# A change to a kernel

A Trainium2 kernel in raw Bass. Each change is traced through the code before it is run; then its result is given, and at the end why.

## The inputs

From the reference program:

~~~python
kernel_name = 'mk_adaln_d2_jaxref_r8_42ce68'
~~~

The reference program's inputs, by name, type and shape:

~~~text
L0_attn_x: float32 [2, 1024, 128]
L0_attn_W_rvk: float32 [384, 128]
L0_attn_W_out: float32 [128, 128]
L0_attn_time_decay: float32 [128]
L0_attn_time_first: float32 [128]
L0_ffn_Wr: float32 [128, 8]
L0_ffn_br: float32 [8]
L0_ffn_W1: float32 [8, 128, 512]
L0_ffn_b1: float32 [8, 512]
L0_ffn_W2: float32 [8, 512, 128]
L0_ffn_b2: float32 [8, 128]
L0_c: float32 [2, 128]
L0_wmod: float32 [128, 768]
L1_attn_time_maa_x: float32 [1, 1, 128]
L1_attn_time_maa_w: float32 [1, 1, 128]
L1_attn_time_maa_k: float32 [1, 1, 128]
L1_attn_time_maa_v: float32 [1, 1, 128]
L1_attn_time_maa_r: float32 [1, 1, 128]
L1_attn_time_maa_g: float32 [1, 1, 128]
L1_attn_maa_w1: float32 [128, 160]
L1_attn_maa_w2: float32 [5, 32, 128]
L1_attn_time_decay: float32 [1, 1, 128]
L1_attn_td_w1: float32 [128, 64]
L1_attn_td_w2: float32 [64, 128]
L1_attn_u: float32 [16, 8]
L1_attn_Wr: float32 [128, 128]
L1_attn_Wk: float32 [128, 128]
L1_attn_Wv: float32 [128, 128]
L1_attn_Wg: float32 [128, 128]
L1_attn_Wo: float32 [128, 128]
L1_attn_ln_g: float32 [128]
L1_attn_ln_b: float32 [128]
L1_ffn_W1: float32 [8, 512, 128]
L1_ffn_W2: float32 [8, 128, 512]
L1_ffn_Wr: float32 [8, 128]
L1_c: float32 [2, 128]
L1_wmod: float32 [128, 768]
~~~

## The kernel

This version passes the check below. Parts that the changes do not touch are left out, as marked.

~~~python
from contextlib import ExitStack
import numpy as np
import concourse.bass as bass
from concourse import mybir
F32 = mybir.dt.float32
F32R = mybir.dt.float32r
I32 = mybir.dt.int32
ALU = mybir.AluOpType
ACT = mybir.ActivationFunctionType
AX_X = mybir.AxisListType.X
P = 128
NB = 2
T = 1024
N = NB * T
BLK = 512
NBLK = N // BLK
BPB = T // BLK
NT = T // P
NE = 8
FH = 512
NC = FH // P
HALVES = 2 * NB
# ... lines 23 to 30 stand in the diff
EMIX = 32
EDEC = 64
# ... lines 33 to 43 left out
SLOTS = BPB * HK
KVR_PAIR = ((0, 1, 3), (2, 0, 1))
TABLE = ("gelu_and_others", "silu_and_others")
EXP = ("natural_log_exp_and_others", "exp_and_others")
LOG = "natural_log_exp_and_others"
# ... lines 49 to 74 stand in the diff
    for _ in parts:
        pass
def merged(order, **streams):
    for parts in streams.values():
        next(parts, None)
    for item in order.split():
        for _ in range(int(item[1:] or 1)):
            next(streams[item[0]], None)
    for parts in streams.values():
        run(parts)
def woven(*stages):
    due = [[next(parts), parts] for parts in stages]
    while due:
        first = min(due, key=lambda d: d[0])
        yield first[0]
        first[0] = next(first[1], None)
# ... lines 91 to 95 left out
def program(nc, x_d, wrvk_d, wout0_d, cols_d, wmod_d, wp_d, b1_d, b2_d, br_d, wr_d,
            maaw1_d, maaw2_d, tdw1_d, tdw2_d, wproj_d, const_d, out_d, gate_d):
    h_rows = [nc.dram_tensor(f"h_rows{h}", (T, P), F32, kind="Internal").ap() for h in range(HALVES)]
    y_rows = [nc.dram_tensor(f"y_rows{h}", (TOPK * T, P), F32, kind="Internal").ap() for h in range(HALVES)]
    with ExitStack() as ctx:
        def sb(name, shape, dt=F32):
            return ctx.enter_context(nc.sbuf_tensor(name, shape, dt))
        def sem(name):
            return ctx.enter_context(nc.semaphore(name))
        x = sb("x", [P, N])
        H = sb("H", [P, NB, T + 1])
        w_ring = sb("w_ring", [P, WR, 2 * FH])
        xg = sb("xg", [P, XG, P])
        xs = sb("xs", [P, 2, GRP * P])
        hid = sb("hid", [P, HID, NC * P])
        ys = sb("ys", [P, YR, P])
        htok = sb("htok", [P, NT, P])
        v_hi = sb("v_hi", [P, T], F32R)
        v_lo = sb("v_lo", [P, T], F32R)
        sel = sb("sel", [P, HK, P], F32R)
# ... lines 116 to 122 left out
        cond = sb("cond", [P, 2 * NB])
        one_c = sb("one_c", [P, 2, 2, NB])
# ... lines 125 to 131 stand in the diff
        maaw2 = sb("maaw2", [P, P])
        maaw2g = sb("maaw2g", [EMIX, P])
# ... lines 134 to 137 left out
        ident = consts[:, 9, :]
# ... lines 139 to 146 left out
        pidx = sb("pidx", [P, 1])
# ... lines 148 to 160 left out
        who = sb("who", [P, 2, NQ])
        inblk = sb("inblk", [P, TOPK * NT, 2, NQ])
        ohq = sb("ohq", [P, TOPK * NT, NQ])
        skip = sb("skip", [P, NQ])
        expert = sb("expert", [P, 2, NQ], I32)
        dest = sb("dest", [P, 2, NQ], I32)
# ... lines 167 to 173 stand in the diff
        def blk(ap, i):
            return ap[:, i * BLK:(i + 1) * BLK]
        def view(width):
            a = arena[:, at[0]:at[0] + width]
            at[0] += width
# ... lines 179 to 182 left out
        A0 = []
# ... lines 184 to 187 left out
        at[0] = ln_end
        late = {k: view(T) for k in ("xx", "mixA", "mixB", "td1", "xf0", "xf1")}
        inrow = [arena[:, 2 * T * b:2 * T * (b + 1)].rearrange("p (i j) -> p i j", j=P) for b in range(NB)]
        yt = view(TOPK * T).rearrange("p (k t n) -> p k t n", k=TOPK, n=P)
        A1 = [{k: view(T) for k in ("K", "R", "V", "dec", "G")}]
# ... lines 193 to 197 left out
        kv = [blk(mixA[0], i) for i in range(2)]
        prod = [blk(mixB[0], 0), blk(mixB[0], 1), blk(td1[0], 0)]
        S = [view(BLK + 1), view(BLK + 1)]
        PP = ctx.enter_context(nc.psum_tensor("PP", [P, 8, BLK], F32))
        def per_batch(name):
            return [sem(f"{name}{b}") for b in range(NB)]
        s_x = [sem(f"x_loaded{i}") for i in range(NBLK)]
        s_cols, s_small, s_mod_in = sem("cols_loaded"), sem("small_loaded"), sem("mod_loaded")
        s_a0w, s_a1w = sem("attn0_weights_loaded"), sem("attn1_weights_loaded")
        s_const, s_set = sem("consts_loaded"), sem("constants_set")
        s_silu, s_modps, s_mod = sem("cond_silu"), sem("mod_products"), sem("mod_ready")
        s_chain = sem("dve_chain")
        s_mean, s_xc, s_sq = per_batch("ln_mean"), per_batch("ln_centred"), per_batch("ln_squared")
        s_var, s_dg, s_rs = per_batch("ln_var"), per_batch("ln_inverse_on_diagonal"), per_batch("ln_inverse_spread")
        s_h = per_batch("ln_h")
# ... lines 213 to 219 stand in the diff
        s_logit, s_lev, s_lexp = sem("logits"), sem("logits_shifted"), sem("logits_exp")
        s_hps, s_htok, s_hrow = sem("h_turned"), sem("h_turned_copied"), sem("h_rows_stored")
        s_taken, s_rank, s_expert = sem("experts_taken"), sem("ranks_counted"), sem("block_experts")
        s_inrow, s_inv, s_idx = sem("slots_spread"), sem("slots_inverted"), sem("slot_indices")
        s_b1q, s_b2q = sem("block_bias1"), sem("block_bias2")
        s_w = [sem(f"expert_loaded{p}") for p in range(WR)]
        s_xg = [sem(f"rows_gathered{p}") for p in range(XG)]
# ... lines 227 to 233 stand in the diff
        s_ruk, s_q, s_y0 = sem("attn1_ruk"), sem("attn1_q"), sem("attn1_y0")
        s_vsp, s_vb, s_kv = sem("attn1_v_split"), sem("attn1_v_spread"), sem("attn1_kv")
        s_S, s_prod, s_yps, s_y = sem("attn1_state"), sem("attn1_r_state"), sem("attn1_y_added"), sem("attn1_y")
        s_gm, s_gc, s_gs, s_gv = sem("gn_mean"), sem("gn_centred"), sem("gn_squared"), sem("gn_var")
        s_ge, s_gr = sem("gn_inverse_expanded"), sem("gn_inverse_spread")
        s_yn, s_out1, s_done = sem("attn1_gated"), sem("attn1_out"), sem("out_stored")
        def h_blk(i):
            b, o = i // BPB, (i % BPB) * BLK
            return H[:, b, 1 + o:1 + o + BLK]
        def ln_bank(l, b, i):
# ... lines 244 to 249 stand in the diff
            return PP[:, 2 * i:2 * i + 2, :].rearrange("p a n -> p (a n)")
        block = ctx.enter_context(nc.Block())
        def job_bank(b, idx, i):
            return PP[:, (6 if b == 0 else 2 * (idx % 2)) + i, :]
        JOBS = [("mixA", "act"), ("mixB", "act"), ("Mw", "dve"), ("Mk", "dve"), ("td1", "act"), ("Mv", "dve"),
# ... lines 255 to 257 left out
        def read_count(b, idx, i):
            who = JOBS[idx][1]
            before = sum(r == who for _, r in JOBS[:idx])
            jobs = NACT if who == "act" else NDVE
            return (s_mxa if who == "act" else s_mxd), BPB * (jobs * b + before) + i + 1
# ... lines 263 to 271 stand in the diff
            for i in range(BPB):
                sp.dma_start(blk(x, i), blk(x_d, i)).then_inc(s_x[i], 16)
            sp.dma_start(H[:, :, 1:1 + 6 * P], wmod_d).then_inc(s_mod_in, 16)
            for i in range(BPB, NBLK):
                sp.dma_start(blk(x, i), blk(x_d, i)).then_inc(s_x[i], 16)
# ... lines 277 to 283 stand in the diff
            sp.dma_start(consts[:], const_d[:, HK:, :]).then_inc(s_const, 16)
            sp.dma_start(maaw1[:], maaw1_d).then_inc(s_a1w, 16)
            sp.dma_start(maaw2[:], maaw2_d[0:P, :]).then_inc(s_a1w, 16)
            sp.dma_start(maaw2g[:], maaw2_d[P:P + EMIX, :]).then_inc(s_a1w, 16)
            sp.dma_start(tdw1[:], tdw1_d).then_inc(s_a1w, 16)
# ... lines 289 to 296 left out
            def first_w(h):
                sp.wait_ge(s_expert, h + 1)
                for q in range(WR):
                    load_w(h, q)
            def rows_of_tokens(h):
                for p in range(YR):
# ... lines 303 to 310 stand in the diff
                    load_w(h, q)
                if h == 0:
                    first_w(h + 1)
                rows_of_tokens(h)
                if h in (1, 2):
                    first_w(h + 1)
            for i in range(NBLK):
                sp.wait_ge(s_xup[i // BPB], 3 * BPB + i % BPB + 1)
                sp.dma_start(blk(out_d, i), blk(x, i)).then_inc(s_done, 16)
            sp.wait_ge(s_done, 16 * NBLK)
        @block.gpsimd
# ... lines 322 to 327 stand in the diff
            pool.iota(tile0[:], [[0, NE], [1, NT]], 0, 0, allow_small_or_imprecise_dtypes=True).then_inc(s_set, 1)
            pool.iota(fills[:], [[P, NT]], 0, 0, allow_small_or_imprecise_dtypes=True).then_inc(s_set, 1)
            pool.iota(row1[:], [[P, TOPK * NT]], 1, 1, allow_small_or_imprecise_dtypes=True).then_inc(s_set, 1)
            pool.wait_ge(s_const, 32)
            pool.tensor_copy(sel[:], sel_raw).then_inc(s_set, 1)
# ... lines 333 to 347 left out
            def gathers():
                for h in range(HALVES):
                    for q in range(NQ):
                        yield
                        gather(h, q)
            def scatters():
                for h in range(HALVES):
# ... lines 355 to 395 stand in the diff
            def table(*sets):
                if loaded[0] not in sets:
                    act.preload_act_table_set(sets[0])
                    loaded[0] = sets[0]
# ... lines 400 to 410 left out
            def attn0(b):
                A = A0[b]
                def leave(n, func=ACT.Copy):
                    act.wait_ge(s_kvr[b], n + 1)
                    act.activation(A["KVR"[n]], pair(KVR_PAIR[b][n]), func).then_inc(s_ev0[b][n], 1)
                yield
# ... lines 417 to 436 stand in the diff
            def route(h):
                yield
                act.wait_ge(s_lev, h + 1)
                table(*EXP)
                act.activation(sm3[:, 1, :, :], sm3[:, 0, :, :], ACT.Exp).then_inc(s_lexp, 1)
# ... lines 442 to 449 left out
            def turned(h, g):
                n = NG * h + g
                last = in_group(g)[-1]
# ... lines 453 to 458 left out
            def hidden(h, q):
# ... lines 460 to 463 left out
                if h < NB:
# ... lines 465 to 467 left out
                    for c in range(NC):
                        part = slice(c * P, (c + 1) * P)
                        act.activation(hid[:, n % HID, part], PP[:, n % 2, part], ACT.Gelu,
                                       bias=b1q[:, h % 2, q, c:c + 1]).then_inc(s_hid, 1)
                else:
                    table(TABLE[1])
                    act.activation(hid[:, n % HID, :], PP[:, n % 2, :], ACT.Silu).then_inc(s_hid, NC)
            def weighted(h, q):
                n = NQ * h + q
                act.wait_ge(s_p2, n + 1)
                if q == 0:
# ... lines 479 to 485 stand in the diff
                    for g in range(NG):
                        yield
                        turned(h, g)
# ... lines 489 to 542 left out
            def batch(b):
                yield from layer_norm(0, b)
                yield from attn0(b)
                yield from layer_norm(1, b)
                yield from route(b)
                yield from layer_norm(2, b)
                yield from attn1_proj(b)
                yield from decay(b)
                yield from output_gate(b)
                yield from group_norm(b)
                yield from layer_norm(3, b)
                yield from route(NB + b)
            merged(ORDER["ACT"], a=batch(0), b=batch(1), t=all_turned(), h=all_hidden(), w=all_weighted())
        @block.tensor
        def _(pe):
            def modulation():
                yield
                pe.wait_ge(s_silu, 1)
                pe.wait_ge(s_mod_in, 16)
                for l in range(2):
                    for j in range(6):
                        at0 = (l * 6 + j) * NB
                        last = pe.matmul(PP[:, 0, at0:at0 + NB], H[:, l, 1 + j * P:1 + (j + 1) * P],
                                         cond[:, l * NB:(l + 1) * NB], start=True, stop=True)
                last.then_inc(s_modps, 1)
            def layer_norm(l, b):
# ... lines 569 to 585 left out
                for i in range(BPB):
                    pe.wait_ge(s_sq[b], k0 + i + 1)
                    for n in range(BLK // P):
                        last = pe.matmul(ln_bank(l, b, i)[:, n:n + 1], blk(sq[b], i)[:, n * P:(n + 1) * P],
# ... lines 590 to 595 left out
            def attn0(b):
                for n, at0 in enumerate((2 * P, P, 0)):
# ... lines 598 to 604 left out
                    for i in range(BPB):
                        last = pe.matmul(PP[:, 2 * KVR_PAIR[b][n] + i, :], wrvk[:, at0:at0 + P],
                                         h_blk(BPB * b + i), start=True, stop=True)
                    last.then_inc(s_kvr[b], 1)
            def attn0_out(b):
# ... lines 610 to 615 left out
                for i in range(BPB):
                    pe.matmul(side(i), wout0[:], blk(A0[b]["p"], i), start=True, stop=True).then_inc(s_out0[b], 1)
            def route(h):
                F, b = h // NB, h % NB
                yield
# ... lines 621 to 627 stand in the diff
                    pe.wait_ge(s_idx, 1)
                if h == NB:
                    pe.wait_ge(s_h[1], 3 * BPB)
                if h == NB + 1:
                    pe.wait_ge(s_idx, h)
                for n in range(NT):
                    last = pe.matmul(rest[:, n * NE:(n + 1) * NE], H[:, b, 1 + n * P:1 + (n + 1) * P], wr[:, F, :],
                                     start=True, stop=True)
                last.then_inc(s_logit, 1)
                for k in range(2):
# ... lines 638 to 642 left out
                    for n in range(4):
                        at = 1 + (4 * k + n) * P
                        last = pe.transpose(rest[:, n * P:(n + 1) * P], H[:, b, at:at + P], ident)
# ... lines 646 to 653 left out
                for k in range(2):
                    yield
                    pe.wait_ge(s_inrow, 2 * h + k + 1)
                    for n in range(NT):
                        i = NT * k + n
                        last = pe.matmul(rest[:, 0:2 * NQ], inrow[b][:, i, :], inblk[:, i].rearrange("p a q -> p (a q)"),
                                         start=(i == 0), stop=(i == TOPK * NT - 1))
                last.then_inc(s_inv, 1)
            def turned(h, g):
                n = NG * h + g
                if n:
                    pe.wait_ge(s_xs, n)
# ... lines 666 to 680 stand in the diff
                last.then_inc(s_p1, 1)
            def stage2(h, q):
# ... lines 683 to 693 stand in the diff
                                     start=(c == 0 and h >= NB), stop=(c == NC - 1))
                last.then_inc(s_p2, 1)
            def all_turned():
                for h in range(HALVES):
                    for g in range(NG):
                        yield
                        if h == 0 and g == 0:
                            pe.wait_ge(s_ev0[1][0], 1)
                        if h == NB and g == 0:
                            pe.wait_ge(s_h[1], 3 * BPB)
                        turned(h, g)
            def all_first():
                for h in range(HALVES):
                    for q in range(NQ):
                        yield
                        if h == 0 and q == 0:
                            pe.wait_ge(s_ev0[1][1], 1)
                        if h == NB and q == 0:
                            pe.wait_ge(s_mxa, BPB * NB * NACT)
                            pe.wait_ge(s_mxd, BPB * NB * NDVE)
                        stage1(h, q)
            def all_second():
                for h in range(HALVES):
                    for q in range(NQ):
                        yield
                        if h == 0 and q == 0:
# ... lines 720 to 738 stand in the diff
                    for i in range(BPB):
                        yield
                        if idx > b:
                            pe.wait_ge(*read_count(b, idx - 1 - b, i))
                        rows = P
                        if name in ("mixA", "mixB"):
                            pe.wait_ge(s_xmx, BPB * b + i + 1)
                            lhs, rows = (maaw1[:, 0:P], P) if name == "mixA" else (maaw1[:, P:5 * EMIX], EMIX)
# ... lines 747 to 755 left out
                        elif name == "td1":
                            pe.wait_ge(s_xf, BPB * 5 * b + i + 1)
                            lhs, src, rows = tdw1[:], xf[b][0], EDEC
# ... lines 759 to 766 left out
            def attn1_state(b):
                def bonus(i):
                    pe.wait_ge(s_ruk, BPB * b + i + 1)
                    if i:
                        pe.wait_ge(s_kv, SLOTS * b + HK * i)
# ... lines 772 to 784 stand in the diff
                    if i and j == 0:
                        pe.wait_ge(s_y, BPB * b + i)
                    pe.matmul(side(1), consts[:, j, :], prod[n % 3], start=(j == 0), stop=(j == HK - 1),
                              skip_group_check=True).then_inc(s_yps, 1)
# ... lines 789 to 794 left out
                def sums(i):
                    for j in range(HK):
                        yield (ST_BLOCK * i + ST_GATHER + j)
                        gather(i, j)
# ... lines 799 to 803 left out
            def group_norm(b):
# ... lines 805 to 811 left out
                for i in range(BPB):
                    pe.wait_ge(s_gs, BPB * b + i + 1)
                    for n in range(BLK // P):
                        last = pe.matmul(side(i)[:, n * heads:(n + 1) * heads], blk(yy[b], i)[:, n * P:(n + 1) * P],
# ... lines 816 to 818 left out
                for i in range(BPB):
                    pe.wait_ge(s_ge, BPB * b + i + 1)
                    for n in range(BLK // P):
                        last = pe.matmul(side(i)[:, n * P:(n + 1) * P], blk(yy[b], i)[:, n * P:(n + 1) * P], ident,
# ... lines 823 to 828 left out
            def batch(b):
                yield from layer_norm(0, b)
                yield from attn0(b)
                yield from attn0_out(b)
                yield from layer_norm(1, b)
                yield from route(b)
                yield from finish(b)
                yield from layer_norm(2, b)
                yield from attn1_proj(b)
                yield from attn1_state(b)
# ... lines 839 to 846 stand in the diff
            def link(ins):
                chain[0] += 1
                ins.then_inc(s_chain, 1)
                dve.wait_ge(s_chain, chain[0])
            def col(c):
                return cols[:, c:c + 1]
            def modulation():
                yield
                dve.wait_ge(s_modps, 1)
                link(dve.tensor_copy(mod[:].rearrange("p l j b -> p (l j b)"), PP[:, 0, 0:2 * 6 * NB]))
                for l in range(2):
                    sc, ga = mod[:, l, 1:6:3, :], mod[:, l, 2:6:3, :]
                    dve.tensor_scalar(one_c[:, l], sc, 1.0, None, ALU.add).then_inc(s_mod, 1)
                    link(dve.tensor_scalar(gate_sgn[:, l], ga, 0.0, 2.0, ALU.is_ge, ALU.mult))
                    link(dve.tensor_scalar(gate_sgn[:, l], gate_sgn[:, l], -1.0, None, ALU.add))
                    link(dve.tensor_tensor(gate_abs[:, l], gate_sgn[:, l], ga, ALU.mult))
                    dve.scalar_tensor_tensor(gate[:, l], gate_abs[:, l], GATE_FLOOR, gate_sgn[:, l], ALU.max,
                                             ALU.mult).then_inc(s_mod, 1)
                dve.wait_ge(s_silu, 2)
                link(dve.tensor_scalar(wdec[:], wdec[:], -1.0, None, ALU.mult))
# ... lines 867 to 873 stand in the diff
                v, y, w = at
# ... lines 875 to 879 left out
            def layer_norm(l, b):
# ... lines 881 to 898 left out
                for i in range(BPB):
# ... lines 900 to 905 left out
                    dve.tensor_scalar(h_blk(k), blk(xc[b], i), mod[:, L, 3 * half, b:b + 1], None, ALU.add).then_inc(s_h[b], 1)
# ... lines 907 to 913 stand in the diff
                prev = A["pp"][:, 0:T]
                dve.wait_ge(s_ev0[b][0], 1)
                dve.tensor_tensor_scan(A["pp"][:, 1:T + 1], wdec[:, 0:1].broadcast_to([P, T]), A["K"], NEG_BIG,
                                       ALU.add, ALU.max).then_inc(s_pp[b], 1)
# ... lines 918 to 971 stand in the diff
                    k = BPB * b + i
                    dve.wait_ge(s_out0[b], i + 1)
                    dve.scalar_tensor_tensor(blk(x, k), side(i), gate[:, 0, 0, b:b + 1], blk(x, k),
                                             ALU.mult, ALU.add).then_inc(s_xup[b], 1)
            def over_experts(k):
                return small[:, k, :].unsqueeze(2).broadcast_to([P, NT, NE])
            def route(h):
                F, b, p = h // NB, h % NB, h % 2
# ... lines 980 to 1040 left out
                gates = small[:, 9:9 + TOPK, :].rearrange("p k t -> p (k t)")
                dve.tensor_tensor(inblk[:, :, 1, :], ohq[:], gates.unsqueeze(2).broadcast_to([P, TOPK * NT, NQ]),
                                  ALU.mult).then_inc(s_inrow, 1)
                dve.tensor_tensor(inrow[b][:, half:], upto[:].unsqueeze(1).broadcast_to([P, half, P]),
                                  spot[:, 3, half:].unsqueeze(2).broadcast_to([P, half, P]), ALU.is_equal).then_inc(s_inrow, 1)
# ... lines 1046 to 1052 stand in the diff
                                           b1[:].rearrange("p (e c) -> p c e", c=NC).unsqueeze(1).broadcast_to([P, NQ, NC, NE]),
                                           ALU.mult))
# ... lines 1055 to 1058 left out
                link(dve.tensor_scalar(skip[:], rest[:, 0:NQ], 0.0, NOWHERE, ALU.is_equal, ALU.mult))
                link(dve.scalar_tensor_tensor(dest[:, p, :], rest[:, 0:NQ], -1.0, skip[:], ALU.add, ALU.add))
                dve.tensor_scalar(source[:, p, :], dest[:, p, :], T - 1, None, ALU.bitwise_and).then_inc(s_idx, 1)
            def finish(h):
# ... lines 1063 to 1071 stand in the diff
                    h = h_blk(BPB * b + i)
                    hprev = H[:, b, i * BLK:(i + 1) * BLK]
                    dve.wait_ge(s_h[b], BPB * 3)
                    link(dve.tensor_tensor(blk(xx[b], i), hprev, h, ALU.subtract))
# ... lines 1076 to 1078 left out
                for idx, (name, reader) in enumerate(JOBS):
                    if reader != "dve":
                        continue
                    for i in range(BPB):
                        yield
                        at = blk(xf[b][f % 2], i)
# ... lines 1085 to 1092 left out
            def attn1_state(b):
                A = A1[b]
                def outer(i, j):
                    n = SLOTS * b + HK * i + j
# ... lines 1097 to 1107 stand in the diff
                        link(dve.tensor_copy(S[n % 2][:, 0:1], start))
                    dve.wait_ge(s_kv, n + 1)
                    dve.tensor_tensor_scan(S[n % 2][:, 1:BLK + 1], blk(A["dec"], i), kv[n % 2], start, ALU.mult,
                                           ALU.add).then_inc(s_S, 1)
# ... lines 1112 to 1117 stand in the diff
                def take(i):
                    dve.wait_ge(s_yps, SLOTS * b + HK * (i + 1))
                    dve.wait_ge(s_y0, BPB * b + i + 1)
                    dve.tensor_tensor(blk(yy[b], i), blk(y0[b], i), side(1), ALU.add).then_inc(s_y, 1)
                def states(i):
                    yield (ST_BLOCK * i + 2)
                    bonus(i)
                    for j in range(HK + 1):
                        yield (ST_BLOCK * i + ST_OUTER + j)
                        if j < HK:
                            outer(i, j)
                        if j:
                            state(i, j - 1)
# ... lines 1131 to 1139 left out
                    dve.scalar_tensor_tensor(blk(yy[b], i), blk(A["R"], i), col(C_U1), blk(A["K"], i), ALU.mult,
                                             ALU.mult).then_inc(s_ruk, 1)
# ... lines 1142 to 1146 left out
                dve.tensor_copy(v_hi[:], A["V"]).then_inc(s_vsp, 1)
                dve.wait_ge(s_vsp, 2 * b + 1)
                dve.tensor_tensor(v_lo[:], A["V"], v_hi[:].bitcast(F32), ALU.subtract).then_inc(s_vsp, 1)
# ... lines 1150 to 1179 left out
            def batch(b):
                if b == 0:
                    yield from routing_constants()
                yield from layer_norm(0, b)
# ... lines 1184 to 1190 stand in the diff
                yield from finish(b)
                yield from layer_norm(2, b)
                yield from attn1_proj(b)
                yield from attn1_state(b)
# ... lines 1195 to 1202 stand in the diff
    from concourse.bass_utils import run_bass_kernel_spmd as _run
    I = {k: np.asarray(v) for k, v in inputs.items()}
# ... lines 1205 to 1216 left out
    def expert_pack(w1, w2):
        w2 = w2.reshape(NE, NC, P, P).transpose(0, 2, 1, 3).reshape(NE, P, FH)
        return np.concatenate([w1, w2], axis=2)
    rows = np.arange(P)
# ... lines 1221 to 1261 left out
~~~

## The check

Each version is built for the chip and then run in the instruction-level simulator with its race detector on. The run must end, and the outputs must be finite and agree with the reference within bounds. A version can fail by a data race, a semaphore race, a deadlock, NaN or inf, wrong values, a read of memory that it has not written, or a refusal by the build. The simulator fills memory that was never written with NaN and refuses most reads of bytes that still belong to an earlier tile.

## Change 1, to the kernel above

~~~diff
--- before.py
+++ after.py
@@ -23,8 +23,9 @@
 TOPK = 2
 NQ = (TOPK * T + NE * (P - 1)) // P
 GRP = 4
-NG = (NQ + GRP - 1) // GRP
-XG, WR, YR, HID = 8, 6, 4, 2
+FIRST = (0, 1) + tuple(range(GRP, NQ, GRP))
+NG = len(FIRST)
+XG, WR, YR, HID = 8, 6, 8, 2
 NOWHERE = float(1 << 20)
 ROUND = 12582912.0
 HK = 8
@@ -49,26 +50,10 @@
 TANH = ("exp_and_others", "gelu_and_others", "silu_and_others", "sigmoid_and_others")
 SIGMOID = "sigmoid_and_others"
 ORDER = {
-    "POOL":
-        "a4 b4 g15 s2 g5 s g s g2 s6 g s g3 s g s2 g3 s g s2 g2 s g2 s g s2 g3 s g s2 g2 s g s g s2 g s11 a4 "
-        "s a s a4 s a s a3 s a3 s2 g16 s g b s b g b s b2 g b g b2 s g3 b s b s b3 s b3 s16 g11 s2 g2 s2 g2 s "
-        "g2 s2 g s2 g2 s2 g2 s g s11",
-    "ACT":
-        "a b a2 b2 a6 b3 a b2 a3 t h t h b w2 h t h w2 h2 b2 w2 b h t h w2 h2 w h w2 t h2 w h w2 h t h w h w2 "
-        "h2 w t h w h w2 h t h w h w2 h2 w t h w h w2 h w h a w t h w h2 w2 h t h a w2 a3 h a3 w a4 h a7 t w "
-        "h2 w2 h2 w2 h2 w2 h w h2 w2 a2 b a2 b a b17 t2 h w h w h w t h w h w h w h w t h2 w2 b h w h t w h2 "
-        "w2 h2 w b t w h w h2 w2 h2 w b2 w h b w h2 w2 t h2 w2 t h2 w2 h t w h2 w2 h2 w2 t h2 w2 h w t h2 w2 "
-        "h w t h2 w2 h2 w2 h w h2 w2 h w",
-    "PE":
-        "a m a b2 a b a3 b3 a10 t f b t f b s2 b t f2 s b s t f2 b s b s b f2 s b s t f2 s f s b2 s f2 t s f "
-        "s2 f2 s t f s2 f2 s f s t f s2 f2 s t f s2 f2 s f s t f s2 f a s a f a s f a s t f2 a s2 f2 s a s a6 "
-        "t a f a5 s a6 f a8 s f2 a2 s a s a f a f a3 s a4 s a8 f a f s a2 s a3 f a3 s a2 f2 a2 s a s a2 b a b "
-        "a2 b a b a b a b a b a b4 a b3 a2 b18 t b t f t b s b f b s b2 f b2 s b3 f b3 s b2 t b4 f b s f b2 s "
-        "b2 f b4 s b2 f2 b2 s b s b t f b s f2 s t f b s2 f2 b s b s f b s f2 s b s f2 b s b s f b f s f b s2 "
-        "b2 a2 t f2 s2 t f2 s2 f t s f2 s2 f2 s2 t f2 s2 f s t f2 s2 f t s f2 s2 f2 s2 f s f2 s2 f s b2",
-    "DVE":
-        "a2 m b a b a2 b2 a9 b a b a b2 a b a2 b2 a b a5 b15 a44 b a2 b a2 b a b a2 b3 a b a b a2 b2 a b45 a2 "
-        "b2",
+    "PE": "",
+    "ACT": "",
+    "POOL": "",
+    "DVE": "",
 }
 ST_BLOCK, ST_SPREAD, ST_OUTER, ST_GATHER, ST_TAKE = HK + 2, 2, 3, 5, HK + 6
 def run(parts):
@@ -125,7 +110,7 @@
         gate = sb("gate", [P, 2, 2, NB])
         wdec = sb("wdec", [P, 1])
         b1 = sb("b1", [P, NE * NC])
-        b2 = sb("b2", [NE, P])
+        b2 = sb("b2", [P, P])
         br = sb("br", [P, NE])
         wr = sb("wr", [P, 2, NE])
         maaw1 = sb("maaw1", [P, 5 * EMIX])
@@ -167,7 +152,7 @@
         source = sb("source", [P, 2, NQ], I32)
         slot_gate = sb("slot_gate", [P, 2, NQ])
         b1q = sb("b1q", [P, 2, NQ, NC])
-        b2q = sb("b2q", [NE, 2, NQ])
+        b2q = sb("b2q", [P, 2, NQ])
         b1x = sb("b1x", [P, NQ, NC, NE])
         arena = sb("arena", [P, 26 * T + 8])
         at = [0]
@@ -213,7 +198,8 @@
         s_xup = per_batch("x_updated")
         s_kvr = per_batch("attn0_products")
         s_ev0 = list(zip(per_batch("attn0_k_evacuated"), per_batch("attn0_v_evacuated"), per_batch("attn0_r_evacuated")))
-        s_pp, s_arg, s_argp = per_batch("attn0_running_max"), per_batch("attn0_exp_args"), per_batch("attn0_pool_args")
+        s_pp, s_arg = per_batch("attn0_running_max"), per_batch("attn0_exp_args")
+        s_aa, s_bb = per_batch("attn0_numerator_scan"), per_batch("attn0_denominator_scan")
         s_exp, s_e2v = per_batch("attn0_exps"), per_batch("attn0_weighted_values")
         s_den, s_ln, s_rden = per_batch("attn0_denominator"), per_batch("attn0_log"), per_batch("attn0_denominator_inverse")
         s_wkv, s_out0 = per_batch("attn0_wkv"), per_batch("attn0_out")
@@ -227,7 +213,8 @@
         s_xt, s_xs = sem("rows_turned"), sem("rows_turned_copied")
         s_p1, s_hid, s_p2, s_ys = sem("first_products"), sem("hidden"), sem("second_products"), sem("rows_weighted")
         s_sc = [sem(f"rows_scattered{p}") for p in range(YR)]
-        s_yt, s_fin = sem("rows_of_tokens"), sem("token_sums")
+        s_yt = [sem(f"rows_of_tokens{k}") for k in range(BPB)]
+        s_sum, s_fin = sem("token_sums"), sem("token_sums_turned")
         s_mx, s_mxa, s_mxd = sem("attn1_proj_products"), sem("attn1_act_read"), sem("attn1_dve_read")
         s_xmx, s_xf = sem("attn1_mixed_input"), sem("attn1_mix_ready")
         s_wexp, s_dec, s_G = sem("attn1_decay_rate"), sem("attn1_decay"), sem("attn1_output_gate")
@@ -244,6 +231,10 @@
             return PP[:, (4 if (l, b) in ((0, 1), (2, 1)) else 6) + i, :]
         def side(i):
             return PP[:, 6 + i, :]
+        def spread_bank(j):
+            return PP[:, 3 if j % 2 else 6, :]
+        def sums(h, k):
+            return side(k) if h >= NB else rest
         turn = PP[:, 4, :]
         rest = PP[:, 5, :]
         def pair(i):
@@ -263,9 +254,9 @@
         def job(name):
             return [n for n, _ in JOBS].index(name)
         def group(q):
-            return q // GRP
+            return sum(q >= first for first in FIRST) - 1
         def in_group(g):
-            return range(GRP * g, min(GRP * (g + 1), NQ))
+            return range(FIRST[g], (FIRST + (NQ,))[g + 1])
         @block.sync
         def _(sp):
             sp.dma_start(cols[:], cols_d).then_inc(s_cols, 16)
@@ -277,7 +268,8 @@
             sp.dma_start(wrvk[:], wrvk_d).then_inc(s_a0w, 16)
             sp.dma_start(wout0[:], wout0_d).then_inc(s_a0w, 16)
             sp.dma_start(b1[:], b1_d).then_inc(s_small, 16)
-            sp.dma_start(b2[:], b2_d).then_inc(s_small, 16)
+            sp.wait_ge(s_set, 3)
+            sp.dma_start(b2[0:NE, :], b2_d).then_inc(s_small, 16)
             sp.dma_start(br[:], br_d.partition_broadcast(P)).then_inc(s_small, 16)
             sp.dma_start(wr[:], wr_d).then_inc(s_small, 16)
             sp.dma_start(sel_raw, const_d[:, 0:HK, :]).then_inc(s_const, 16)
@@ -303,8 +295,11 @@
                     sp.wait_ge(s_sc[p], 16 * ((NQ * (h + 1) - 1 - p) // YR + 1))
                 if h:
                     sp.wait_ge(s_fin, BPB * h)
-                sp.dma_start(yt.rearrange("p k t n -> p (k t) n"),
-                             y_rows[h].rearrange("(a p) n -> p a n", p=P)).then_inc(s_yt, 16)
+                rows = y_rows[h].rearrange("(r t p) n -> p r t n", r=TOPK, p=P)
+                for k in range(BPB):
+                    part = slice(4 * k, 4 * k + 4)
+                    for r in range(TOPK):
+                        sp.dma_start(yt[:, r, part, :], rows[:, r, part, :]).then_inc(s_yt[k], 16)
             first_w(0)
             for h in range(HALVES):
                 for q in range(WR, NQ):
@@ -322,6 +317,7 @@
         def _(pool):
             pool.memset(jmean[:], 1.0 / P).then_inc(s_set, 1)
             pool.memset(ones[:], 1.0).then_inc(s_set, 1)
+            pool.memset(b2[:], 0.0).then_inc(s_set, 1)
             pool.memset(H[:, :, 0:1], 0.0).then_inc(s_set, 1)
             pool.iota(upto[:], [[1, P]], 0, 0, allow_small_or_imprecise_dtypes=True).then_inc(s_set, 1)
             pool.iota(pidx[:], [[0, 1]], 0, 1, allow_small_or_imprecise_dtypes=True).then_inc(s_set, 1)
@@ -355,41 +351,7 @@
                     for q in range(NQ):
                         yield
                         scatter(h, q)
-            def states(b):
-                for i in range(BPB):
-                    for j in range(HK):
-                        n = SLOTS * b + HK * i + j
-                        yield
-                        pool.wait_ge(s_S, n + 1)
-                        if n % SLOTS == 0:
-                            pool.wait_ge(s_mx, BPB * len(JOBS) * (b + 1))
-                        if n >= 3:
-                            pool.wait_ge(s_yps, n - 2)
-                        pool.tensor_tensor(prod[n % 3], blk(A1[b]["R"], i), S[n % 2][:, 0:BLK], ALU.mult).then_inc(s_prod, 1)
-            def attn0_args(b):
-                A = A0[b]
-                yield
-                pool.wait_ge(s_ev0[b][0], 1)
-                pool.wait_ge(s_pp[b], 1)
-                pool.tensor_tensor(A["dE2"], A["K"], A["pp"][:, 1:T + 1], ALU.subtract).then_inc(s_argp[b], 1)
-                yield
-                pool.wait_ge(s_arg[b], 2)
-                pool.tensor_tensor(A["d1"], A["pp"][:, 0:T], A["p"], ALU.subtract).then_inc(s_argp[b], 1)
-            def attn0_values(b):
-                A = A0[b]
-                yield
-                pool.wait_ge(s_exp[b], 2)
-                pool.wait_ge(s_ev0[b][1], 1)
-                pool.wait_ge(s_arg[b], 3)
-                pool.tensor_tensor(A["K"], A["dE2"], A["V"], ALU.mult).then_inc(s_e2v[b], 1)
-                yield
-                pool.wait_ge(s_exp[b], 4)
-                pool.tensor_tensor(A["p"], A["d2"], A["V"], ALU.mult).then_inc(s_e2v[b], 1)
-            def batch(b):
-                yield from attn0_args(b)
-                yield from attn0_values(b)
-                yield from states(b)
-            merged(ORDER["POOL"], a=batch(0), b=batch(1), g=gathers(), s=scatters())
+            merged(ORDER["POOL"], g=gathers(), s=scatters())
         @block.scalar
         def _(act):
             loaded = [None]
@@ -417,20 +379,20 @@
                 leave(0)
                 yield
                 leave(1)
-                for name, (count, value) in (("dE1", (s_arg, 1)), ("dE2", (s_argp, 1)), ("d2", (s_arg, 3)), ("d1", (s_argp, 2))):
+                for name, (count, value) in (("dE1", (s_arg, 1)), ("dE2", (s_arg, 2)), ("d2", (s_arg, 4)), ("d1", (s_arg, 5))):
                     yield
                     act.wait_ge(count[b], value)
                     table(*EXP)
                     act.activation(A[name], A[name], ACT.Exp).then_inc(s_exp[b], 1)
-                if b == 0:
-                    d, first = A["pp"][:, 0:T], A["dE2"]
-                    yield
-                    act.wait_ge(s_den[b], 1)
-                    act.wait_ge(s_e2v[b], 1)
-                    table(LOG)
-                    act.activation(first, d, ACT.Ln).then_inc(s_ln[b], 1)
-                    act.wait_ge(s_ln[b], 1)
-                    act.activation(first, first, ACT.Exp, scale=-1.0).then_inc(s_rden[b], 1)
+                d, first = A["pp"][:, 0:T], A["dE2"]
+                yield
+                act.wait_ge(s_den[b], 1)
+                act.wait_ge(s_bb[b], 1)
+                act.wait_ge(s_e2v[b], 1)
+                table(LOG)
+                act.activation(first, d, ACT.Ln).then_inc(s_ln[b], 1)
+                act.wait_ge(s_ln[b], 1)
+                act.activation(first, first, ACT.Exp, scale=-1.0).then_inc(s_rden[b], 1)
                 yield
                 table(SIGMOID)
                 leave(2, ACT.Sigmoid)
@@ -479,7 +441,7 @@
                     act.wait_ge(s_idx, h + 1)
                 if n >= YR:
                     act.wait_ge(s_sc[n % YR], 16 * (n // YR))
-                act.activation(ys[:, n % YR, :], PP[:, 2 + n % 2, 0:P], ACT.Copy,
+                act.activation(ys[:, n % YR, :], PP[:, 2, (n % 2) * P:(n % 2 + 1) * P], ACT.Copy,
                                scale=slot_gate[:, h % 2, q:q + 1]).then_inc(s_ys, 1)
             def all_turned():
                 for h in range(HALVES):
@@ -621,7 +583,7 @@
                 pe.wait_ge(s_h[b], BPB * (2 * F + 2))
                 pe.wait_ge(s_small, 16 * 4)
                 pe.wait_ge(s_const, 32)
-                pe.wait_ge(s_set, 10)
+                pe.wait_ge(s_set, 11)
                 if h == 0:
                     pe.wait_ge(s_ev0[1][0], 1)
                 if h == 1:
@@ -666,15 +628,16 @@
                 for q in in_group(g):
                     m = NQ * h + q
                     pe.wait_ge(s_xg[m % XG], 16 * (m // XG + 1))
-                    pe.transpose(turn[:, (q % GRP) * P:(q % GRP + 1) * P], xg[:, m % XG, :], ident).then_inc(s_xt, 1)
+                    o = (q - FIRST[g]) * P
+                    pe.transpose(turn[:, o:o + P], xg[:, m % XG, :], ident).then_inc(s_xt, 1)
             def stage1(h, q):
                 n = NQ * h + q
                 pe.wait_ge(s_w[n % WR], 16 * (n // WR + 1))
-                if q % GRP == 0:
+                if q in FIRST:
                     pe.wait_ge(s_xs, NG * h + group(q) + 1)
                 if n >= 2:
                     pe.wait_ge(s_hid, NC * (n - 1))
-                g, o = NG * h + group(q), (q % GRP) * P
+                g, o = NG * h + group(q), (q - FIRST[group(q)]) * P
                 for c in range(NC):
                     last = pe.matmul(PP[:, n % 2, c * P:(c + 1) * P], w_ring[:, n % WR, c * P:(c + 1) * P],
                                      xs[:, g % 2, o:o + P], start=True, stop=True)
@@ -683,11 +646,11 @@
                 n = NQ * h + q
                 if n >= 2:
                     pe.wait_ge(s_ys, n - 1)
-                ps = PP[:, 2 + n % 2, 0:P]
+                ps = PP[:, 2, (n % 2) * P:(n % 2 + 1) * P]
                 if h < NB:
                     if q == 0:
                         pe.wait_ge(s_b2q, h + 1)
-                    pe.matmul(ps, b2q[:, h % 2, q:q + 1].broadcast_to([NE, P]), b2[:], start=True, stop=False)
+                    pe.matmul(ps, b2q[:, h % 2, q:q + 1].broadcast_to([P, P]), b2[:], start=True, stop=False)
                 for c in range(NC):
                     pe.wait_ge(s_hid, NC * n + c + 1)
                     last = pe.matmul(ps, hid[:, n % HID, c * P:(c + 1) * P], w_ring[:, n % WR, FH + c * P:FH + (c + 1) * P],
@@ -720,19 +683,22 @@
                             pe.wait_ge(s_ev0[1][2], 1)
                         stage2(h, q)
             def finish(h):
+                b = h % NB
                 for k in range(BPB):
                     yield
-                    pe.wait_ge(s_yt, 16 * (h + 1))
-                    if k == 0:
-                        pe.wait_ge(s_idx, NB * (h // NB) + 2 if h != 1 else 2)
-                        if h % NB:
-                            pe.wait_ge(s_xup[0], BPB * (2 * (h // NB) + 2))
+                    pe.wait_ge(s_sum, BPB * h + k + 1)
+                    if h >= NB:
+                        pe.wait_ge(s_h[1], 4 * BPB)
+                        if b:
+                            pe.wait_ge(s_xup[0], 4 * BPB)
+                    elif k == 0:
+                        pe.wait_ge(s_idx, 2)
+                        if b:
+                            pe.wait_ge(s_xup[0], 2 * BPB)
                     else:
-                        pe.wait_ge(s_xup[h % NB], BPB * (2 * (h // NB) + 1) + k)
+                        pe.wait_ge(s_xup[b], BPB + k)
                     for n in range(BLK // P):
-                        for r in range(TOPK):
-                            last = pe.matmul(rest[:, n * P:(n + 1) * P], yt[:, r, 4 * k + n, :], ident,
-                                             start=(r == 0), stop=(r == TOPK - 1))
+                        last = pe.transpose(sums(h, k)[:, n * P:(n + 1) * P], yt[:, 0, 4 * k + n, :], ident)
                     last.then_inc(s_fin, 1)
             def attn1_proj(b):
                 for idx, (name, reader) in enumerate(JOBS):
@@ -772,13 +738,13 @@
                     pe.matmul(side(0), headones, blk(yy[b], i), start=True, stop=True).then_inc(s_q, 1)
                 def spread(i, j):
                     n = SLOTS * b + HK * i + j
-                    if j:
-                        pe.wait_ge(s_kv, n)
-                    else:
+                    if j == 0:
                         pe.wait_ge(s_vsp, 2 * (b + 1))
                         pe.wait_ge(s_y0, BPB * b + i + 1)
-                    pe.matmul(side(0), sel[:, j, :], blk(v_lo, i), start=True, stop=False)
-                    pe.matmul(side(0), sel[:, j, :], blk(v_hi, i), start=False, stop=True).then_inc(s_vb, 1)
+                    elif n >= 2:
+                        pe.wait_ge(s_kv, n - 1)
+                    pe.matmul(spread_bank(j), sel[:, j, :], blk(v_lo, i), start=True, stop=False)
+                    pe.matmul(spread_bank(j), sel[:, j, :], blk(v_hi, i), start=False, stop=True).then_inc(s_vb, 1)
                 def gather(i, j):
                     n = SLOTS * b + HK * i + j
                     pe.wait_ge(s_prod, n + 1)
@@ -839,8 +805,10 @@
                 yield from group_norm(b)
                 yield from layer_norm(3, b)
                 yield from route(NB + b)
-                yield from finish(NB + b)
-            merged(ORDER["PE"], a=batch(0), b=batch(1), m=modulation(), t=all_turned(), f=all_first(), s=all_second())
+                if b:
+                    yield from finish(NB + b)
+            merged(ORDER["PE"], a=batch(0), b=batch(1), m=modulation(), t=all_turned(), f=all_first(), s=all_second(),
+                   e=finish(NB))
         @block.vector
         def _(dve):
             chain = [0]
@@ -867,7 +835,7 @@
                 dve.wait_ge(s_mod, 4)
             def routing_constants():
                 yield
-                dve.wait_ge(s_set, 8)
+                dve.wait_ge(s_set, 9)
                 dve.tensor_scalar(earlier[:], upto[:], pidx[:, 0:1], None, ALU.is_gt)
                 link(dve.tensor_scalar(tile0[:], tile0[:], 0.0, None, ALU.is_gt))
             def inverse_root(at):
@@ -907,7 +875,7 @@
             def attn0_exponents(b):
                 A = A0[b]
                 yield
-                dve.wait_ge(s_set, 10)
+                dve.wait_ge(s_set, 11)
                 dve.memset(A["pp"][:, 0:1], NEG_BIG)
                 dve.memset(A["aa"][:, 0:1], 0.0)
                 link(dve.memset(A["bb"][:, 0:1], 0.0))
@@ -918,54 +886,51 @@
                 dve.wait_ge(s_pp[b], 1)
                 dve.scalar_tensor_tensor(A["dE1"], prev, wdec[:, 0:1], A["pp"][:, 1:T + 1], ALU.add,
                                          ALU.subtract).then_inc(s_arg[b], 1)
+                dve.tensor_tensor(A["dE2"], A["K"], A["pp"][:, 1:T + 1], ALU.subtract).then_inc(s_arg[b], 1)
                 yield
                 dve.scalar_tensor_tensor(A["p"], A["K"], col(C_U0), prev, ALU.add, ALU.max).then_inc(s_arg[b], 1)
-                dve.wait_ge(s_arg[b], 2)
+                dve.wait_ge(s_arg[b], 3)
                 dve.scalar_tensor_tensor(A["d2"], A["K"], col(C_U0), A["p"], ALU.add, ALU.subtract).then_inc(s_arg[b], 1)
+                dve.tensor_tensor(A["d1"], prev, A["p"], ALU.subtract).then_inc(s_arg[b], 1)
             def attn0_denominator(b):
                 A = A0[b]
                 yield
                 dve.wait_ge(s_exp[b], 2)
-                link(dve.tensor_tensor_scan(A["bb"][:, 1:T + 1], A["dE1"], A["dE2"], 0.0, ALU.mult, ALU.add))
+                dve.tensor_tensor_scan(A["bb"][:, 1:T + 1], A["dE1"], A["dE2"], 0.0, ALU.mult, ALU.add).then_inc(s_bb[b], 1)
+                dve.wait_ge(s_ev0[b][1], 1)
+                dve.wait_ge(s_arg[b], 5)
+                dve.tensor_tensor(A["K"], A["dE2"], A["V"], ALU.mult).then_inc(s_e2v[b], 1)
                 yield
                 den = A["pp"][:, 0:T]
                 dve.wait_ge(s_exp[b], 4)
+                dve.wait_ge(s_bb[b], 1)
                 link(dve.tensor_tensor(den, A["d1"], A["bb"][:, 0:T], ALU.mult))
                 dve.tensor_tensor(den, den, A["d2"], ALU.add).then_inc(s_den[b], 1)
                 yield
                 dve.wait_ge(s_e2v[b], 1)
-                link(dve.tensor_tensor_scan(A["aa"][:, 1:T + 1], A["dE1"], A["K"], 0.0, ALU.mult, ALU.add))
+                dve.tensor_tensor_scan(A["aa"][:, 1:T + 1], A["dE1"], A["K"], 0.0, ALU.mult, ALU.add).then_inc(s_aa[b], 1)
             def attn0_numerator(b):
                 A = A0[b]
                 yield
+                dve.wait_ge(s_ev0[b][1], 1)
+                dve.wait_ge(s_exp[b], 4)
+                dve.tensor_tensor(A["p"], A["d2"], A["V"], ALU.mult).then_inc(s_e2v[b], 1)
+                dve.wait_ge(s_aa[b], 1)
                 link(dve.tensor_tensor(A["d1"], A["d1"], A["aa"][:, 0:T], ALU.mult))
                 yield
                 dve.wait_ge(s_e2v[b], 2)
                 link(dve.tensor_tensor(A["d1"], A["d1"], A["p"], ALU.add))
-            def attn0_quotient0():
-                A = A0[0]
+            def attn0_quotient(b):
+                A = A0[b]
                 den = A["pp"][:, 0:T]
                 yield
-                dve.wait_ge(s_rden[0], 1)
+                dve.wait_ge(s_rden[b], 1)
                 link(dve.tensor_tensor(den, den, A["dE2"], ALU.mult))
                 link(dve.scalar_tensor_tensor(den, den, -2.0, A["dE2"], ALU.add, ALU.mult))
                 yield
                 link(dve.tensor_tensor(A["d1"], A["d1"], den, ALU.mult))
-                dve.wait_ge(s_ev0[0][2], 1)
-                dve.scalar_tensor_tensor(A["p"], A["d1"], -1.0, A["R"], ALU.mult, ALU.mult).then_inc(s_wkv[0], 1)
-            def attn0_quotient1():
-                A = A0[1]
-                den = A["pp"][:, 0:T]
-                for c in range(4):
-                    yield
-                    if c == 0:
-                        dve.wait_ge(s_den[1], 1)
-                    part = slice(c * T // 4, (c + 1) * T // 4)
-                    link(dve.reciprocal(den[:, part], den[:, part]))
-                yield
-                link(dve.tensor_tensor(A["d1"], A["d1"], den, ALU.mult))
-                dve.wait_ge(s_ev0[1][2], 1)
-                dve.tensor_tensor(A["p"], A["d1"], A["R"], ALU.mult).then_inc(s_wkv[1], 1)
+                dve.wait_ge(s_ev0[b][2], 1)
+                dve.scalar_tensor_tensor(A["p"], A["d1"], -1.0, A["R"], ALU.mult, ALU.mult).then_inc(s_wkv[b], 1)
             def attn0_add(b):
                 yield
                 for i in range(BPB):
@@ -1046,7 +1011,7 @@
                 if F == 0:
                     yield
                     dve.wait_ge(s_small, 16 * 4)
-                    dve.tensor_scalar(b2q[:, p, :], who[0:NE, 1, :], pidx[0:NE, 0:1], None, ALU.is_equal).then_inc(s_b2q, 1)
+                    dve.tensor_scalar(b2q[:, p, :], who[:, 1, :], pidx[:, 0:1], None, ALU.is_equal).then_inc(s_b2q, 1)
                     link(dve.tensor_tensor(over[:], upto[:, 0:NE].unsqueeze(1).broadcast_to([P, NQ, NE]),
                                            who[:, 1, :].unsqueeze(2).broadcast_to([P, NQ, NE]), ALU.is_equal))
                     link(dve.tensor_tensor(b1x[:], over[:].unsqueeze(2).broadcast_to([P, NQ, NC, NE]),
@@ -1063,9 +1028,14 @@
                 F, b = h // NB, h % NB
                 for k in range(BPB):
                     yield
+                    part = slice(4 * k, 4 * k + 4)
+                    dve.wait_ge(s_yt[k], 16 * TOPK * (h + 1))
+                    dve.tensor_tensor(yt[:, 0, part, :], yt[:, 0, part, :], yt[:, 1, part, :], ALU.add).then_inc(s_sum, 1)
+                for k in range(BPB):
+                    yield
                     dve.wait_ge(s_fin, BPB * h + k + 1)
                     at = blk(x, BPB * b + k)
-                    dve.scalar_tensor_tensor(at, rest, gate[:, F, 1, b:b + 1], at, ALU.mult, ALU.add).then_inc(s_xup[b], 1)
+                    dve.scalar_tensor_tensor(at, sums(h, k), gate[:, F, 1, b:b + 1], at, ALU.mult, ALU.add).then_inc(s_xup[b], 1)
             def attn1_proj(b):
                 for i in range(BPB):
                     yield
@@ -1097,11 +1067,13 @@
                     dve.wait_ge(s_vb, n + 1)
                     if n >= 2:
                         dve.wait_ge(s_S, n - 1)
-                    dve.tensor_tensor(kv[n % 2], blk(A["K"], i), side(0), ALU.mult).then_inc(s_kv, 1)
+                    dve.tensor_tensor(kv[n % 2], blk(A["K"], i), spread_bank(j), ALU.mult).then_inc(s_kv, 1)
                 def state(i, j):
                     n = SLOTS * b + HK * i + j
                     if n >= 2:
                         dve.wait_ge(s_prod, n - 1)
+                    if n >= 3:
+                        dve.wait_ge(s_yps, n - 2)
                     start = 0.0
                     if i:
                         start = carry[:, j:j + 1]
@@ -1112,6 +1084,8 @@
                     if i == 0:
                         dve.wait_ge(s_S, n + 1)
                         link(dve.tensor_copy(carry[:, j:j + 1], S[n % 2][:, BLK:BLK + 1]))
+                    dve.wait_ge(s_S, n + 1)
+                    dve.tensor_tensor(prod[n % 3], blk(A["R"], i), S[n % 2][:, 0:BLK], ALU.mult).then_inc(s_prod, 1)
                 def bonus(i):
                     dve.wait_ge(s_q, BPB * b + i + 1)
                     dve.tensor_tensor(blk(y0[b], i), blk(A["V"], i), side(0), ALU.mult).then_inc(s_y0, 1)
@@ -1184,7 +1158,7 @@
                 yield from attn0_exponents(b)
                 yield from attn0_denominator(b)
                 yield from attn0_numerator(b)
-                yield from attn0_quotient1() if b else attn0_quotient0()
+                yield from attn0_quotient(b)
                 yield from attn0_add(b)
                 yield from layer_norm(1, b)
                 yield from route(b)
@@ -1195,8 +1169,9 @@
                 yield from group_norm(b)
                 yield from layer_norm(3, b)
                 yield from route(NB + b)
-                yield from finish(NB + b)
-            merged(ORDER["DVE"], a=batch(0), b=batch(1), m=modulation())
+                if b:
+                    yield from finish(NB + b)
+            merged(ORDER["DVE"], a=batch(0), b=batch(1), m=modulation(), e=finish(NB))
 def kernel(**inputs):
     import concourse.bacc as _bacc
     from concourse import mybir as _mybir
~~~

### Trace

**Step 1. Inventory, in diff order.**
- `FIRST`, `NG`, `YR`: groups now start at 0, 1, 4, 8 and so on; the `ys` ring grows from 4 to 8.
- `ORDER`: all four strings become empty.
- `b2` and `b2q` go from NE to P partitions.
- Semaphores: `s_argp` goes; `s_aa`, `s_bb`, `s_sum` and a per-k `s_yt` list arrive.
- `spread_bank` uses banks 3 and 6. `sums` uses banks 6 and 7, or `rest` (bank 5).
- `group` and `in_group` follow `FIRST`.
- SP: waits `s_set` 3 before the `b2` load and splits the `yt` loads.
- Pool: adds the `b2` memset; drops `states`, `attn0_args` and `attn0_values`.
- ACT: new `s_arg` counts, the Ln path for both batches, and a bank 2 half in `weighted`.
- PE: `s_set` 11, new offsets, `stage2` on halves of bank 2, `finish` by transpose, spreading into two banks, an `e` stream.
- DVE: takes over Pool's work, a common quotient, sums in `finish`, an `e` stream.

**Step 2. Group constants.** NQ = (2048 + 8·127)//128 = 23, so `FIRST` = (0, 1, 4, 8, 12, 16, 20) and NG = 7. Group sizes are 1, 3, 4, 4, 4, 4, 3, a total of 23. The largest offset is 3·P, which fits `turn` and GRP·P. At q = 1, `group` returns 1 and `stage1` waits `s_xs` for NG·h + 2. Consistent.

**Step 3. Constants set by Pool.** The memsets of `jmean`, `ones` and `b2` make `s_set` 3, in that order on Pool. `b2` covers all 128 partitions before the DMA fills rows 0 to 7. Do the later totals agree? One extra increment turns 10 into 11 and 8 into 9, as the waits do. Pool's memset completion increments its own semaphore. `b2q[:, h%2, q:q+1]` is written on 128 partitions from `who[:, 1, :]`; rows past 7 multiply zeros in `b2`. Growth: `ys` gains 4·512 = 2048 bytes per partition. The total cannot be formed, since the other buffers are partly omitted.

**Step 4. What do empty orders do?** `merged` first calls `next(parts, None)` once on each stream, which stops at its first `yield`. Then `for item in order.split()` makes no trip, because `"".split()` is empty. Then `run(parts)` exhausts each stream in keyword order. PE therefore issues all of `batch(0)`, then all of `batch(1)`, then `modulation`, `all_turned`, `all_first`, `all_second` and `finish(NB)`. ACT issues `batch(0)`, `batch(1)`, `t`, `h`, `w`. DVE issues `batch(0)`, `batch(1)`, `m`, `e`. Pool issues all gathers, then all scatters.

**Step 5. Can PE finish `batch(0)`?** `route(0)` contains `if h == 0: pe.wait_ge(s_ev0[1][0], 1)`. That semaphore rises in ACT's `leave(0)` for b = 1, after `act.wait_ge(s_kvr[b], n + 1)`, so `s_kvr[1]` must reach 1. Its increment is `last.then_inc(s_kvr[b], 1)` in PE's `attn0(1)`, inside `batch(1)`. Could priming have issued it? `batch(1)` begins with `layer_norm(0, 1)`, then `attn0`. One `next` reaches only the first yield; the start of `layer_norm` is omitted, but the old PE order also needed further `b` items. Even if priming ran ahead into it, step 6 gives a second cycle free of this question.

**Step 6. Second cycle.** PE's `finish(0)`, in `batch(0)`, waits `s_sum` ≥ 1. DVE raises `s_sum` after `s_yt[0]` ≥ 32. SP's `rows_of_tokens(0)` waits on `s_sc[p]`, fed by Pool's scatters. The rows they scatter are `ys`, written by ACT's `weighted` after `act.wait_ge(s_p2, n + 1)`. `s_p2` rises in PE's `stage2`, in stream `s`, which follows both batches. PE waits on its own later instruction. ACT's `weighted` also sits after both ACT batches. No schedule avoids this.

**Step 7. Modulation.** `modulation` begins with `yield`, so priming issues none of it. DVE's `layer_norm(0, 0)` writes `h_blk` using `mod[:, L, 3 * half, b:b + 1]`, yet `link(dve.tensor_copy(mod...))` now follows all of `batch(0)` and `batch(1)`. If DVE's `layer_norm` waits on `s_mod`, DVE stops there: `s_mod` comes from its own later code. If it does not, `mod` is read unwritten. The lines at 881 to 898 and 900 to 905 are left out, so which of the two holds is not shown. The final `dve.wait_ge(s_mod, 4)` in `modulation` would have made a separate wait unnecessary, so an unwritten read stays possible. The same holds for `H`: the `wmod_d` load targets it, and PE reads it only in the late modulation.

**Step 8. `yt` and the sums.** `s_yt[k]` gains 2·16 = 32 per h, and DVE waits `16 * TOPK * (h + 1)`, the full count of both loads. The Trainium skill's DMA page says that only the full increment means the data has landed, and that two DMAs in flight on one semaphore mix their counts. Here the wait takes the sum of both, and the next h's loads follow `sp.wait_ge(s_fin, BPB * h)`, so no later DMA fills the count.

**Step 9. Shared bank 2.** `stage2(n)` writes `PP[:, 2, (n % 2) * P:...]` after `s_ys` ≥ n − 1, meaning tiles up to n − 2 have been read. ACT may then be reading tile n − 1 in the other half of the same bank. For n = 2 the wait is 1, and `weighted(1)` is not covered. The Trainium skill's PSUM page says that a TensorE write against a ScalarE read in one bank and quadrant collides even at disjoint columns. This is a real bank conflict, but `stage2` lies behind the blocked `batch(0)` and is never reached.

**Step 10. Moved attention work.** `dE2` gives `s_arg` 2, `p` 3, `d2` 4 and `d1` 5, which matches the ACT waits 1, 2, 4, 5. The `A["K"]` overwrite waits `s_arg` 5, so all readers of K are done. `aa` is closed by `s_aa`, `bb` by `s_bb`. In `state`, `prod[n % 3]` is rewritten after `s_yps` ≥ n − 2, which covers the gather of n − 3. Both inputs and the output are SBUF on DVE, which is legal.

**Step 11. Weighing.** The cycle of step 6 is certain under any timing. The bank 2 conflict lies behind it. The unwritten read of `mod` could surface earlier, but depends on omitted lines. The forecast is a deadlock, with an unwritten or NaN read as the main alternative.

Verdict before the run: it deadlocks (chance of passing: 2 in 100).

### Result

The version deadlocked.

~~~text
DeadlockException: Deadlock detected!
simulate(): machine quiescent with 11 timeline(s) still parked — deadlock:
  Core 0: DVE waits for an instruction of its own.
  Core 0: DVE is stuck at I-5783 (EventSemaphore, just before kernel.py:872): mod_ready (Sem113) is 0 and must be >= 4. DVE I-7176 (TensorScalarPtr, kernel.py:827) would add 1, but comes 799 instructions after this wait, on the same engine; 3 more instructions would add to it.
  Core 0: ACT is stuck at I-2273 (Activation, kernel.py:377): attn0_products0 (Sem131) is 0 and must be >= 1. PE I-3280 (Matmult, kernel.py:568) would add 1, but comes 2 instructions after I-3278, where PE is stuck; 2 more instructions would add to it.
  Core 0: SP is stuck at I-75 (TensorLoad, kernel.py:287): block_experts (Sem169) is 0 and must be >= 1. DVE I-5941 (TensorScalarPtr, kernel.py:988) would add 1, but comes 90 instructions after I-5783, where DVE is stuck; 3 more instructions would add to it.
  Core 0: PL is stuck at I-1526 (EventSemaph
~~~

## Trying a fix

Steps 4 and 7 found it: with `ORDER` empty, DVE at I-5783 needs mod_ready 4, raised 799 instructions later in its own `modulation`. Orders must interleave the streams, also closing step 6's cycle, with 28 groups and `e`. Step 9's shared bank needs a stricter `s_ys` wait.

~~~diff
--- before.py
+++ after.py
@@ -51,8 +51,22 @@
 SIGMOID = "sigmoid_and_others"
 ORDER = {
-    "PE": "",
-    "ACT": "",
-    "POOL": "",
-    "DVE": "",
+    "POOL":
+        "g15 s2 g5 s g s g2 s6 g s g3 s g s2 g3 s g s2 g2 s g2 s g s2 g3 s g s2 g2 s g s g s2 g s18 "
+        "g16 s4 g4 s3 g3 s16 g16 s4 g4 s3 g3 s16",
+    "ACT":
+        "a b a2 b2 a6 b3 a b3 a3 t h t h b w2 h t h t w2 h2 b2 w2 b h t h w2 h2 w h w2 t h2 w h w2 h t h w h w2 "
+        "h2 w t h w h w2 h t h w h w2 h2 w t2 h w h w2 h w h a w t h w h2 w2 h t h a w2 a3 h a3 w a4 h a7 t w "
+        "h2 w2 h2 w2 h2 w2 h w h2 w2 a2 b a2 b a b22 "
+        "t h t h w t h w h w t h w h w h w t h w h w h w h w t h w h w h w h w t h w h w h w h w h w h w h w h w2 "
+        "t h t h w t h w h w t h w h w h w t h w h w h w h w t h w h w h w h w t h w h w h w h w h w h w h w h w2",
+    "PE":
+        "a m a b2 a b a3 b3 a10 t f b t f b s2 b t f2 t s b s t f2 b s b s b f2 s b s t f2 s f s b2 s f2 t s f "
+        "s2 f2 s t f s2 f2 s f s t f s2 f2 s t f s2 f2 s f t s t f s2 f a s a f a s f a s t f2 a s2 f2 s a s a6 "
+        "t a f a5 s a6 f a8 s f2 a2 s a s a f a f a3 s a4 s a8 f a f s a2 s a3 f a3 s a2 f2 a2 s a s a2 b a b "
+        "a2 b a b a b a b a b a b4 a b3 a2 b65 "
+        "t f t f t s f s t f s f s t f s f s f s t f s f s f s f s t f s f s f s f s f s f s f s f s f s f s f s2 e2 "
+        "t f t f t s f s t f s f s t f s f s f s t f s f s f s f s t f s f s f s f s f s f s f s f s f s f s f s2 b2",
+    "DVE":
+        "a2 m b a b a2 b2 a9 b a b a b2 a b a2 b2 a b a5 b12 a46 b3 a2 b a2 b a b a2 b3 a b a b a2 b2 a b45 e4 b4",
 }
 ST_BLOCK, ST_SPREAD, ST_OUTER, ST_GATHER, ST_TAKE = HK + 2, 2, 3, 5, HK + 6
@@ -645,6 +659,6 @@
             def stage2(h, q):
                 n = NQ * h + q
-                if n >= 2:
-                    pe.wait_ge(s_ys, n - 1)
+                if n:
+                    pe.wait_ge(s_ys, n)
                 ps = PP[:, 2, (n % 2) * P:(n % 2 + 1) * P]
                 if h < NB:
~~~

`modulation` now comes before the first scaled write, both routes before the first experts, and each half's experts before its `finish`. The orders count 92 tiles, 28 groups and the four-part DVE `finish`. The `s_ys` wait keeps TensorE out of bank 2 while ScalarE reads it. Yield counts in left-out lines are likely but inferred from the removed strings; a miscount gives another deadlock, and a bank or arena hazard may still surface. Chance of passing: 62 in 100.

The patched version passed the check.

The run confirms that the refilled orders cure the deadlock; the patched version was not run on a chip. The forecast's "both routes before the first experts" is likely false: PE issues `t f` after six `b` items, probably short of `route(1)`. Positions rest on counts guessed at left-out lines. Nor must a miscount give another deadlock, as the forecast has it: a miscount only shifts items, and `merged` runs what is left over. `b65` and the stricter `s_ys` wait give up overlap. That wait was not tested alone, so its need is unproven by the run.

## Why change 1 failed

The deciding rule comes from the code: an in-order instruction stream cannot pass a wait whose increment stands later in it. The Trainium skill's PSUM page calls the VectorE queue strict FIFO, so a chip would hang too. Before the change, the DVE order began `a2 m`, which issued the modulation early, and the PE order interleaved the PE streams.

The trace in hindsight. The forecast was right. Step 4 decided it, by expanding the empty orders. Steps 5 and 6 describe genuine PE cycles, but PE was already stuck before either: the message puts it at I-3278, ahead of the first product of `attn0(0)`, which `batch(0)` issues before `route(0)` and `finish(0)`. The reported cycle is the one that step 7 left conditional on omitted lines. False in step 7: "an unwritten read stays possible"; DVE does wait before that read. The sentence on `H` that follows it falls too: PE's `modulation` waits on `s_mod_in` before it reads `H`, and DVE's wait keeps its write of `h_blk` behind that read. That also removes the "main alternative" of step 11 as far as it rests on `mod`.

Step 9's bank conflict was never reached in the failing run, and the patched version closes it, so no run shows whether the check would report it. Its arithmetic holds: at n = 2 the wait is `s_ys` ≥ 1. The kernel before the change lacks the conflict, because its `PP[:, 2 + n % 2, 0:P]` alternates banks 2 and 3.

To carry over. When a change empties or reorders the string that interleaves generator streams, expand the merged order for each engine and check that no wait needs, directly or through other engines, an increment that stands later in its own stream, starting with one-off setup streams such as `modulation`.
